# A change to a kernel

A Trainium2 kernel in raw Bass. Each change is traced through the code before it is run; then its result is given, and at the end why.

## The inputs

The reference program's inputs, by name, type and shape:

~~~text
x: float32 [8, 1024, 128]
adj: float32 [1024, 1024]
L0_gnn_W1: float32 [256, 128]
L0_gnn_b1: float32 [256]
L0_gnn_g1: float32 [256]
L0_gnn_be1: float32 [256]
L0_gnn_W2: float32 [128, 256]
L0_gnn_b2: float32 [128]
L0_gnn_g2: float32 [128]
L0_gnn_be2: float32 [128]
L1_gnn_W: float32 [128, 128]
L1_gnn_b_lin: float32 [128]
L1_gnn_b: float32 [128]
L2_gnn_W1: float32 [128, 128]
L2_gnn_b1: float32 [128]
L2_gnn_W2: float32 [128, 128]
L2_gnn_b2: float32 [128]
L3_gnn_W: float32 [128, 128]
L3_gnn_a: float32 [256, 1]
~~~

## The kernel

This version passes the check below. Parts that the changes do not touch are left out, as marked.

~~~python
from contextlib import ExitStack, contextmanager
import concourse.bass as bass
from concourse import mybir
ALU = mybir.AluOpType
ACT = mybir.ActivationFunctionType
F32 = mybir.dt.float32
BF16 = mybir.dt.bfloat16
AX_X = mybir.AxisListType.X
P = 128
N = 1024
NT = N // P
RETIRED = []
@contextmanager
def semaphore(nc, name):
# ... lines 15 to 21 left out
def load_adjacency(nc, S, adj, tag="0"):
    with semaphore(nc, "adj_loaded" + tag) as adj_loaded, nc.Block() as block:
# ... lines 24 to 29 left out
def build_constants(nc, S):
    with semaphore(nc, "filled") as filled, semaphore(nc, "selected") as selected, nc.Block() as block:
# ... lines 32 to 41 left out
def clear_reflectors(nc, S):
    with semaphore(nc, "v_cleared") as v_cleared, nc.Block() as block:
# ... lines 44 to 47 left out
def build_laplacian(nc, S, gcn=False):
    A, L, ident = S["adj"], S["L"], S["ident"]
    with ExitStack() as ctx:
        tag = "g" if gcn else "l"
        sem = lambda n: ctx.enter_context(semaphore(nc, tag + n))
        turned = [ctx.enter_context(nc.psum_tensor(f"{tag}lap_turned{k}", [P, 2, 512], F32)) for k in range(2)]
        drow = ctx.enter_context(nc.psum_tensor(tag + "lap_drow", [P, 2, 512], F32))
        st = ctx.enter_context(nc.sbuf_tensor(tag + "lap_stat", [P, 12, NT], F32))
        junk = ctx.enter_context(nc.sbuf_tensor(tag + "lap_junk", [P, N], F32))
        dg = ctx.enter_context(nc.sbuf_tensor(tag + "lap_diag", [P, NT, P], F32))
        rows, cols, diag, deg, root, rinv, tmp, half, pos, dd = (st[:, i, :] for i in range(10))
        tr_done, tr_copied, summed, deg_ready, root_ready, dg_ready, row_ready = map(
            sem, ("lap_tr_done", "lap_tr_copied", "lap_summed", "lap_deg_ready", "lap_root_ready", "lap_dg_ready", "lap_row_ready"))
        chain = sem("lap_chain")
# ... lines 62 to 73 left out
                last = nc.tensor.matmul(drow[:, t // 4, (t % 4) * P:(t % 4) * P + P], S["ones"][:, :], dg[:, t, :],
                                        start=True, stop=True)
# ... lines 76 to 128 left out
NB_P = 32
PADC = 5 * NB_P + 16
XC = N + 5 * NB_P + 1
FILL = {6: 8, 5: 10, 4: 10, 3: 10}
def tridiagonalise(nc, S):
    A, V, ident, ones = S["L"], S["V"], S["ident"], S["ones"]
    dB, eB, hinv = S["dB"], S["eB"], S["hinv"]
    with ExitStack() as ctx:
        sem = lambda n: ctx.enter_context(semaphore(nc, "tri_" + n))
        sb = lambda n, s, d=F32: ctx.enter_context(nc.sbuf_tensor("tri_" + n, s, d))
# ... lines 139 to 142 left out
        rowsum = sb("rowsum", [P, NT]); corr = sb("corr", [P, NT]); t1 = sb("t1", [P, NT]); qa = sb("qa", [P, NT]); q = sb("q", [P, NT])
        zS = sb("zS", [P, NB_P, NT]); BnS = sb("BnS", [P, NB_P, NT]); part = sb("part", [P, 1]); kp = sb("kp", [P, 1]); mu = sb("mu", [P, 1]); tiny = sb("tiny", [P, 1])
        sg = sb("sg", [P, 1]); rt = sb("rt", [P, 1]); S2 = sb("S2", [P, 1]); one_half = sb("one_half", [P, 2]); fl = sb("fl", [P, NB_P]); s4 = sb("s4", [P, NB_P, 2])
        pair = sb("pair", [P, NB_P, 2]); inv = sb("inv", [P, 2])
        prodb = sb("prodb", [P, NT * 2 * NB_P]); prodc = sb("prodc", [P, NT * 2 * NB_P]); tr = sb("tr", [P, NT * 32])
        Cw = sb("Cw", [P, NT, NB_P]); Hw = sb("Hw", [P, NB_P, NT]); Mw = sb("Mw", [P, NB_P, NT]); hot2 = sb("hot2", [P, NB_P]); half_M = sb("half_M", [P, NB_P, NT])
        eS = sb("eS", [P, NB_P]); tauS = sb("tauS", [P, NB_P]); dS = sb("dS", [P, NB_P]); dq = sb("dq", [P, NB_P]); kS = sb("kS", [P, NB_P]); DS = sb("DS", [P, N])
        low = sb("low", [P, P]); half = sb("half", [P, P])
# ... lines 151 to 154 left out
        pivot = lambda s: pbank[:, 2 * s:2 * s + 2]
        kappa = lambda s: kbank[:, s:s + 1]
        sigma_v = kbank[:, NB_P:NB_P + 1]
        names = ("x_ready", "norm_part", "norm_ready", "pivot_ready", "root_ready", "rows_ready", "coefs_ready", "mv_ready", "xm_ready", "inv_ready", "s4_ready",
                 "sM_ready", "vm_ready", "v_ready", "w_ready", "kappa_part", "kappa_ready", "z_ready", "c_ready", "Bn_ready", "pool_step", "chain",
                 "fl_ready", "Cf_ready", "sum_ready", "gx_ready", "t_ready", "vmc_ready", "zh_ready", "norm_again")
        handles = tuple(sem(n) for n in names)
        (x_ready, norm_part, norm_ready, pivot_ready, root_ready, rows_ready, coefs_ready, mv_ready, xm_ready, inv_ready, s4_ready,
         sM_ready, vm_ready, v_ready, w_ready, kappa_part, kappa_ready, z_ready, c_ready, Bn_ready, pool_step, chain,
         fl_ready, Cf_ready, sum_ready, gx_ready, t_ready, vmc_ready, zh_ready, norm_again) = handles
# ... lines 165 to 172 stand in the diff
        last_body = len(bodies) - 1
        few = lambda T: T <= 2
        norm_first = lambda T: T <= 3
        idle = lambda T: FILL.get(T, 0)
        def chunks(b):
            T = NT - b
            return [(m, c0, min(512, T * P - c0)) for m in range(T) for c0 in range(0, T * P, 512)]
        per_chunks = [len(chunks(bd[0])) if k != last_body else 0 for k, bd in enumerate(bodies)]
        count = [bd[2] for bd in bodies]
        chunks_before = [sum(per_chunks[i] * count[i] for i in range(k)) for k in range(len(bodies))]
        panels_before = [sum(count[:k]) for k in range(len(bodies))]
        xcol = lambda b: A[:, b:NT, XC:XC + 1].rearrange("p t o -> p (t o)")
        vcol = lambda b, s: A[:, b:NT, N + s:N + s + 1].rearrange("p t o -> p (t o)")
        wcol = lambda b, s: A[:, b:NT, N + NB_P + s:N + 3 * NB_P + s + 1:2 * NB_P]
        v_w = lambda b: A[:, b:NT, N:N + 2 * NB_P].rearrange("p t (f s) -> p t f s", f=2)
        w_v = lambda t, s: A[:, t, N + NB_P:N + 3 * NB_P].rearrange("p (f s) -> p f s", f=2)[:, :, 0:s]
        @block.gpsimd
        def _(pool):
# ... lines 191 to 199 left out
            for k, (b, it0, cnt, s0, s1) in enumerate(bodies):
                T = NT - b
                for it in range(cnt):
                    pool.wait_ge(window_ready, it + (panels_before[k] + 1))
                    for s in range(s0, s1):
# ... lines 205 to 220 left out
                        else:
# ... lines 222 to 225 left out
                            pool.wait_ge(pool_step, 3 * r + 2)
                            nc.gpsimd.tensor_tensor(Bc[:, b:NT], nB[:, b:NT], half_M[:, s, 0:T], ALU.mult).then_inc(pool_step, 1)
                        pool.wait_ge(vm_ready, r + 1)
                        nc.gpsimd.tensor_tensor(A[:, b:NT, N + s:N + s + 4 * NB_P + 1:2 * NB_P], vm[:, b:NT].unsqueeze(2).broadcast_to([P, T, 3]),
                                                Hw[:, s, 0:T].unsqueeze(2).broadcast_to([P, T, 3]), ALU.add).then_inc(v_ready, 1)
        @block.tensor
        def _(pe):
            def four(out, lhsT, rhs, start=True, stop=True):
# ... lines 234 to 250 stand in the diff
                                                        start=(t == 0), stop=(t == T - 1))
                            if t == T - 1:
# ... lines 253 to 267 stand in the diff
                            if r:
                                pe.wait_ge(w_ready, r)
                            four(rows(s), hot, w_v(b, s)).then_inc(rows_ready, 1)
                            for t in range(T):
                                last = four(coefs(s), A[:, b + t, XC:XC + 1].broadcast_to([P, 32]), w_v(b + t, s), start=(t == 0), stop=(t == T - 1))
                            last.then_inc(coefs_ready, 1)
                        for t in range(first, T):
# ... lines 275 to 288 left out
                        else:
                            pe.wait_ge(kappa_part, r + 1)
                            four(kappa(s), half[:, 0:32], kp[:, :]).then_inc(kappa_ready, 1)
                            four(c_sum, half[:, 0:32], kp[:, :], stop=False)
                        pe.wait_ge(z_ready, r + 1)
                        four(c_sum, hot2[:, s:s + 1].broadcast_to([P, 32]), zS[:, s, 0:1], start=False).then_inc(c_ready, 1)
                    if k == last_body:
                        continue
                    pe.wait_ge(w_ready, s1 - s0)
                    for f in range(2):
                        for t in range(T):
# ... lines 300 to 305 stand in the diff
                            pe.wait_ge(updated, it * per_chunks[k] + (chunks_before[k] + i - 2))
                        g = slice(2 * NB_P * (i % 2), 2 * NB_P * (i % 2 + 1))
                        nc.tensor.matmul(ring[i % 4][:, 0:w], PTa[g, (b + m) * P:(b + m + 1) * P], PTb[g, b * P + c0:b * P + c0 + w],
                                         start=True, stop=True).then_inc(prod_ready, 1)
            S_ = bodies[last_body][4] - bodies[last_body][3]
            pe.wait_ge(w_ready, S_)
# ... lines 312 to 341 stand in the diff
                        else:
                            act.wait_ge(fl_ready, r + 1)
                            nc.scalar.activation(Cf[:, b:NT], Cw[:, b:NT, s], ACT.Copy, scale=fl[:, s:s + 1]).then_inc(Cf_ready, 1)
                        act.wait_ge(inv_ready, r + 1)
                        act.wait_ge(xm_ready, r + 1)
                        nc.scalar.activation(vm[:, b:NT], xm[:, b:NT], ACT.Copy, scale=inv[:, 1:2]).then_inc(vm_ready, 1)
                        if few(T):
                            act.wait_ge(s4_ready, r + 1)
                            act.wait_ge(vm_ready, r + 1)
                            nc.scalar.activation(vmc[:, b:NT], vm[:, b:NT], ACT.Copy, scale=s4[:, s, 1:2]).then_inc(vmc_ready, 1)
# ... lines 352 to 370 stand in the diff
            dve.wait_ge(low_ready, 7)
            V_.memset(tiny[:, :], 1e-30).then_inc(start_ready, 1)
            V_.memset(one_half[:, 0:1], 1.0).then_inc(start_ready, 1)
            V_.memset(one_half[:, 1:2], 0.5).then_inc(start_ready, 1)
            V_.memset(DS[:, :], 0.0).then_inc(start_ready, 1)
            V_.memset(eB[:, :], 0.0).then_inc(start_ready, 1)
            V_.memset(hinv[:, :], 0.0).then_inc(saved, 1)
            dve.wait_ge(start_ready, 5)
            V_.tensor_copy(DS[:, 0:1], A[:, 0, 0:1]).then_inc(start_ready, 1)
            V_.tensor_scalar(xcol(0), A[:, :, 0:1].rearrange("p t o -> p (t o)"), 0.5, None, ALU.mult).then_inc(start_ready, 1)
# ... lines 381 to 408 stand in the diff
                        c3 = lambda a: a[:, b * 2 * NB_P:b * 2 * NB_P + T * 2 * s].rearrange("p (t f s) -> p t f s", f=2, s=s)
                        spread = lambda a: a.rearrange("p (f s) -> p f s", f=2).unsqueeze(1).broadcast_to([P, T, 2, s])
                        trc = tr[:, 0:T * 32].rearrange("p (t m) -> p t m", m=32)[:, :, 0]
                        tm = t1[:, act_t] if s else trc
# ... lines 413 to 442 stand in the diff
                                k_t = mark(ins)
                            else:
                                ins.then_inc(t_ready, 1)
                            dve.wait_ge(inv_ready, r + 1)
                            V_.scalar_tensor_tensor(out=gx[:, act_t], in0=X, scalar=inv[:, 0:1], in1=H_, op0=ALU.mult, op1=ALU.add).then_inc(gx_ready, 1)
                            if s:
                                after(k_t)
                                after(k_c)
                                V_.tensor_tensor(tm, trc, corr[:, act_t], ALU.add).then_inc(t_ready, 1)
                            dve.wait_ge(fl_ready, r + 1)
                            V_.scalar_tensor_tensor(out=s4[:, s, :], in0=one_half[:, :], scalar=inv[:, 0:1], in1=f1.broadcast_to([P, 2]), op0=ALU.mult, op1=ALU.mult).then_inc(s4_ready, 1)
                            dve.wait_ge(t_ready, r + 1)
                            kk = mark(V_.tensor_tensor(qa[:, act_t], tm, Mw[:, s, 0:T], ALU.mult))
# ... lines 456 to 464 left out
                            after(kk)
                            kk = mark(V_.scalar_tensor_tensor(out=q[:, act_t], in0=qa[:, act_t], scalar=c4h, in1=Bc[:, act_t], op0=ALU.mult, op1=ALU.add))
                            if s:
                                after(k_f)
                            V_.scalar_tensor_tensor(out=z, in0=tm, scalar=c4, in1=colf, op0=ALU.mult, op1=ALU.add).then_inc(z_ready, 1)
                            dve.wait_ge(kappa_ready, r + 1)
                            dve.wait_ge(vmc_ready, r + 1)
# ... lines 472 to 512 stand in the diff
                                after(k_c)
                                k_c = mark(V_.tensor_reduce(corr[:, act_t], c3(prodc), mybir.AxisListType.XY, ALU.add))
                            dve.wait_ge(inv_ready, r + 1)
                            if not s:
# ... lines 517 to 523 stand in the diff
                                after(k_t)
                            dve.wait_ge(s4_ready, r + 1)
                            V_.scalar_tensor_tensor(out=x3[:, act_t], in0=tm, scalar=c4, in1=gx[:, act_t], op0=ALU.mult, op1=ALU.mult,
                                                    accum_out=kp[:, 0:1]).then_inc(kappa_part, 1)
                            dve.wait_ge(sM_ready, r + 1)
                            kk = mark(V_.tensor_tensor(qa[:, act_t], tm, sM[:, act_t], ALU.mult))
                            dve.wait_ge(pool_step, 3 * r + 3)
                            V_.scalar_tensor_tensor(out=z, in0=tm, scalar=c4, in1=fB[:, act_t], op0=ALU.mult, op1=ALU.add).then_inc(z_ready, 1)
                            after(kk)
                            kk = mark(V_.tensor_tensor(q[:, act_t], qa[:, act_t], Bc[:, act_t], ALU.add))
                            dve.wait_ge(kappa_ready, r + 1)
                            dve.wait_ge(vm_ready, r + 1)
# ... lines 536 to 546 stand in the diff
                    kk = mark(V_.tensor_tensor(eS[:, s0:s1], pair[:, s0:s1, 1], fl[:, s0:s1], ALU.mult))
                    mark(V_.tensor_tensor(dq[:, f0:s1], zS[:, f0:s1, 0], BnS[:, f0:s1, 0], ALU.subtract))
                    if s0 == 0:
                        mark(V_.tensor_tensor(dq[:, 0:1], zS[:, 0, 0:1], Cw[:, b, 0:1], ALU.subtract))
                    kd = mark(V_.tensor_tensor(tauS[:, s0:s1], pair[:, s0:s1, 1], s4[:, s0:s1, 0], ALU.mult))
                    if few(T):
                        kd = mark(V_.tensor_tensor(kS[:, s0:s1], kappas, s4[:, s0:s1, 1], ALU.mult))
                        kappas = kS[:, s0:s1]
                    after(kk)
                    kk = mark(V_.tensor_tensor(eS[:, s0:s1], pivots, eS[:, s0:s1], ALU.subtract))
                    after(kd)
                    V_.scalar_tensor_tensor(out=dS[:, s0:s1], in0=kappas, scalar=2.0, in1=dq[:, s0:s1], op0=ALU.mult, op1=ALU.subtract).then_inc(panel_done, 1)
# ... lines 559 to 572 stand in the diff
                        V_.tensor_tensor(a, a, ring[i % 4][:, 0:w], ALU.add).then_inc(updated, 1)
                    dve.wait_ge(saved, pn * 4 + 5)
            b = NT - 1
            L_ = NB_P - 1
            c3 = prodb[:, 0:2 * L_].rearrange("p (f s) -> p f s", f=2)
            dve.wait_ge(rows_ready, L_)
            dve.wait_ge(x_ready, L_)
            dve.wait_ge(w_ready, L_)
            dve.wait_ge(saved, 4 * sum(count) + 1)
            V_.tensor_tensor(c3, v_w(b)[:, 0, :, 0:L_], rows(L_).rearrange("p (f s) -> p f s", f=2), ALU.mult).then_inc(last_ready, 1)
            dve.wait_ge(last_ready, 1)
            V_.tensor_reduce(rowsum[:, b:NT], c3, mybir.AxisListType.XY, ALU.add).then_inc(last_ready, 1)
            dve.wait_ge(last_ready, 2)
            V_.tensor_tensor(DS[:, N - 1:N], Cw[:, b, NB_P - 1:NB_P], rowsum[:, b:NT], ALU.add).then_inc(last_ready, 1)
            V_.scalar_tensor_tensor(out=part[:, 0:1], in0=A[:, b, XC:XC + 1], scalar=2.0, in1=ident[:, P - 1:P], op0=ALU.mult, op1=ALU.mult)
# ... lines 588 to 594 stand in the diff
            dve.wait_ge(last_ready, 7)
EPS = 1e-5
NB = 8
D = 128
GR = NB * NT
def flat(ap):
    return ap.rearrange("p a c -> p (a c)")
def norm_relu(nc, S, tag):
    x, h = S["x"], S["h"]
    with ExitStack() as ctx:
        sem = lambda n: ctx.enter_context(semaphore(nc, f"ln{tag}_" + n))
        sb = lambda n, s: ctx.enter_context(nc.sbuf_tensor(f"ln{tag}_" + n, s, F32))
        tot = sb("tot", [P, GR]); mean = sb("mean", [P, GR]); ss = sb("ss", [P, GR]); var = sb("var", [P, GR])
        root = sb("root", [P, GR]); inv = sb("inv", [P, GR]); sq = sb("sq", [P, 2, NT, D])
        chain, centred, squared, summed, var_ready, root_ready = map(
            sem, ("chain", "centred", "squared", "summed", "var_ready", "root_ready"))
# ... lines 611 to 652 left out
def load_rows(nc, S, x):
    with semaphore(nc, "x_loaded") as x_loaded, nc.Block() as block:
# ... lines 655 to 659 left out
def store_rows(nc, S, out):
    with semaphore(nc, "out_stored") as out_stored, nc.Block() as block:
# ... lines 662 to 666 left out
def gcn_layer(nc, S, prm):
    x, h, aT = S["x"], S["h"], S["aT"]
    F2, CH, NC = 2, 512, 2 * NB
    with ExitStack() as ctx:
        sem = lambda n: ctx.enter_context(semaphore(nc, "gcn_" + n))
        sb = lambda n, s: ctx.enter_context(nc.sbuf_tensor("gcn_" + n, s, F32))
# ... lines 673 to 676 left out
        inv = sb("inv", [P, F2]); sc = sb("sc", [P, F2]); bi = sb("bi", [P, F2])
# ... lines 678 to 704 left out
                nc.tensor.transpose(psT[0][:, f, :], w1[:, f, :], S["ident"][:, :]).then_inc(w_turned, 1)
                nc.tensor.transpose(psT[0][:, 2 + f, :], w2[:, f * P:(f + 1) * P], S["ident"][:, :]).then_inc(w_turned, 1)
# ... lines 707 to 731 left out
                    last = nc.tensor.transpose(psT[i % 2][:, s, :], z[:, 0, i * CH + s * P:i * CH + (s + 1) * P], S["ident"][:, :])
# ... lines 733 to 737 left out
        def _(act):
# ... lines 739 to 741 left out
            with act.Fori(0, NB) as b:
# ... lines 743 to 746 left out
                for c in range(2):
                    for f in range(F2):
                        act.wait_ge(z_done, 4 * b + (2 * c + f + 5))
                        nc.scalar.activation(z[:, f, bass.ds(b * N + c * CH, CH)], psZ[2 * c + f][:, :], ACT.Identity,
                                             bias=vec[:, 0, f:f + 1]).then_inc(z_copied, 1)
# ... lines 752 to 811 left out
def attention_layer(nc, S, prm, dot):
    x, h, adj, ident = S["x"], S["h"], S["adj"], S["ident"]
    tag = "dot_" if dot else "gat_"
    T = NT
    ALL = NB * T
    with ExitStack() as ctx:
        sem = lambda n: ctx.enter_context(semaphore(nc, tag + n))
        sb = lambda n, s: ctx.enter_context(nc.sbuf_tensor(tag + n, s, F32))
# ... lines 820 to 823 left out
        tiny = sb("tiny", [P, 1]); mx = sb("mx", [P, NT]); nm = sb("nm", [P, NT]); sm = sb("sm", [P, NT]); ri = sb("ri", [P, NT]); s1 = sb("s1", [P, 2, NT]); s2 = sb("s2", [P, 2, N])
# ... lines 825 to 848 left out
        def _(pe):
# ... lines 850 to 852 left out
            def part(b, what):
# ... lines 854 to 889 left out
            def turn(G):
                pe.wait_ge(ex_ready, G + 1)
                for k in range(2):
                    if G:
                        pe.wait_ge(p_copied, 2 * G - 1 + k)
                    for u in range(4):
                        last = nc.tensor.transpose(psP[k][:, u * P:(u + 1) * P], pr[:, G % 2, (4 * k + u) * P:(4 * k + u + 1) * P], ident[:, :])
                    last.then_inc(p_turned, 1)
# ... lines 898 to 918 left out
        def _(act):
            def part(b, what):
# ... lines 921 to 960 left out
        def _(dve):
# ... lines 962 to 966 left out
                V.tensor_scalar(rep[:, :], S["ones"][:, :], cols[:, 1:2], None, ALU.mult).then_inc(rep_ready, 1)
# ... lines 968 to 974 left out
            def part(b, what):
# ... lines 976 to 985 left out
            def process(G):
# ... lines 987 to 997 left out
                else:
# ... lines 999 to 1003 left out
                    V.tensor_tensor_reduce(out=st, in0=m[:, :], in1=adj[:, t, :], scale=1.0, scalar=-3e38, op0=ALU.add, op1=ALU.max,
                                           accum_out=mx[:, t:t + 1]).then_inc(z_read, 1)
# ... lines 1006 to 1026 left out
def spectral_layer(nc, S, prm):
    x, h, U, UT = S["x"], S["h"], S["U"], S["UT"]
    with ExitStack() as ctx:
        sem = lambda n: ctx.enter_context(semaphore(nc, "spec_" + n))
        sb = lambda n, s: ctx.enter_context(nc.sbuf_tensor("spec_" + n, s, F32))
# ... lines 1032 to 1118 left out
                    last = nc.tensor.transpose(pst[t % 4][:, s // 4, (s % 4) * P:(s % 4 + 1) * P], src[:, s, t * P:(t + 1) * P], S["ident"][:, :])
# ... lines 1120 to 1130 left out
def back_transform(nc, S):
    V_, U = S["V"], S["U"]
    with ExitStack() as ctx:
        sem = lambda n: ctx.enter_context(semaphore(nc, "bt_" + n))
        sb = lambda n, s: ctx.enter_context(nc.sbuf_tensor("bt_" + n, s, F32))
# ... lines 1136 to 1140 left out
        rooted, scaled, gram_done, tri_ready, chain, mm, cp, vt_done, vt_copied, c_done, c_copied, u_done, u_sub, sel = (sem(k) for k in names)
        ident = S["ident"]
# ... lines 1143 to 1213 left out
            V.tensor_tensor(c1[:, :], c1[:, :], S["hinv"][:, :], ALU.mult).then_inc(rooted, 1)
# ... lines 1215 to 1251 left out
    dB, eB, nep, ne2p, lam, ident = S["dB"], S["eB"], S["nep"], S["ne2p"], S["lam"], S["ident"]
# ... lines 1253 to 1255 left out
    W = B * PTS
# ... lines 1257 to 1263 left out
        sem = lambda n: ctx.enter_context(semaphore(nc, "ev_" + n))
# ... lines 1265 to 1277 left out
        turned = ctx.enter_context(nc.psum_tensor("ev_turned", [P, 512], F32))[:, 0:NT]
        pairs = [ctx.enter_context(nc.psum_tensor(f"ev_pairs{k}", [P, 512], F32)) for k in range(2)]
        spread = [ctx.enter_context(nc.psum_tensor(f"ev_spread{k}", [P, 512], F32))[:, 0:ROWS * W] for k in range(2)] + [bank[:, 0:ROWS * W] for bank in pairs]
# ... lines 1281 to 1420 left out
                    def mark(ins):
                        nonlocal k
                        k += 1
                        ins.then_inc(chain, 1)
                        return k
                    def after(m):
                        dve.wait_ge(chain, m)
# ... lines 1428 to 1510 left out
        sem = lambda n: ctx.enter_context(semaphore(nc, "vec_" + n))
# ... lines 1512 to 1530 left out
        eS = sb("eS", [P, J]); thr = sb("thr", [P, J]); m1 = sb("m1", [P, 4]); prodS = sb("prodS", [P, 16]); one16 = sb("one16", [P, 16])
        chain, tables, gamma_ready, abs_ready, right_ready, right_scaled, z_ready, norm_ready, root_ready, factor_ready, scaled = map(
            sem, ("chain", "tables", "gamma_ready", "abs_ready", "right_ready", "right_scaled", "z_ready", "norm_ready", "root_ready", "factor_ready", "scaled"))
# ... lines 1534 to 1561 left out
            def mark(ins):
                n[0] += 1
                ins.then_inc(chain, 1)
                return n[0]
            def after(m):
                dve.wait_ge(chain, m)
# ... lines 1568 to 1824 left out
        S = {"ident": sb("ident", [P, P]), "ident16": sb("ident16", [P, P], BF16), "ones": sb("ones", [P, P]), "deg": sb("deg", [P, NT]),
             "x": sb("x", [P, GR, D])}
# ... lines 1827 to 1900 left out
~~~

## The check

Each version is built for the chip and then run in the instruction-level simulator with its race detector on. The run must end, and the outputs must be finite and agree with the reference within bounds. A version can fail by a data race, a semaphore race, a deadlock, NaN or inf, wrong values, a read of memory that it has not written, or a refusal by the build. The simulator fills memory that was never written with NaN and refuses most reads of bytes that still belong to an earlier tile.

## Change 1, to the kernel above

~~~diff
--- before.py
+++ after.py
@@ -165,8 +165,8 @@
         numbers = sorted(h.num for h in handles)
         starts = [i for i, v in enumerate(numbers) if i == 0 or numbers[i - 1] != v - 1]
         step_ranges = [range(numbers[i], numbers[j - 1] + 1) for i, j in zip(starts, starts[1:] + [len(numbers)])]
-        panel_done, saved, window_ready, turned, turned_copied, prod_ready, updated, start_ready, low_ready, last_ready = map(
-            sem, ("panel_done", "saved", "window_ready", "turned", "turned_copied", "prod_ready", "updated", "start_ready", "low_ready", "last_ready"))
+        panel_done, saved, window_ready, turned, turned_copied, prod_ready, updated, start_ready, low_ready, last_ready, tables_ready, first_part, first_norm, first_root, last_norm = map(
+            sem, ("panel_done", "saved", "window_ready", "turned", "turned_copied", "prod_ready", "updated", "start_ready", "low_ready", "last_ready", "tables_ready", "first_part", "first_norm", "first_root", "last_norm"))
         block = ctx.enter_context(nc.Block())
         LP = P // NB_P
         bodies = [(b, p, 1, 1 if b == p == 0 else 0, NB_P - 1 if (b, p) == (NT - 1, LP - 1) else NB_P) for b in range(NT) for p in range(LP)]
@@ -234,17 +234,30 @@
                 for g in range(4):
                     last = nc.tensor.matmul(out[32 * g:32 * g + 32, :], lhsT, rhs, start=start, stop=stop)
                 return last
+            def first_step(k):
+                b, s = bodies[k][0], bodies[k][3]
+                pe.wait_ge(tables_ready, k + 1)
+                pe.wait_ge(first_part, k + 1)
+                four(pivot(s), Hw[:, s, 0:1].broadcast_to([P, 32]), A[:, b, XC - 1:XC + 1])
+                four(sigma_v, ones[:, 0:32], part[:, :]).then_inc(first_norm, 1)
+            def rows_updated(k, t):
+                if k == 0:
+                    return 1
+                m = bodies[k][0] + t - bodies[k - 1][0]
+                return 1 + chunks_before[k - 1] + sum(c[0] <= m for c in chunks(bodies[k - 1][0]))
             pe.wait_ge(low_ready, 7)
             for k, (b, it0, cnt, s0, s1) in enumerate(bodies):
                 T = NT - b
                 for it in range(cnt):
                     pn = it + panels_before[k]
-                    pe.wait_ge(window_ready, pn + 1)
-                    pe.wait_ge(updated, it * per_chunks[k] + (chunks_before[k] + 1))
+                    if k == 0:
+                        first_step(k)
                     for s in range(s0, s1):
                         r = s - s0
                         hot = Hw[:, s, 0:1].broadcast_to([P, 32])
                         def product(t):
+                            if r == 0:
+                                pe.wait_ge(updated, rows_updated(k, t))
                             for g in range(4):
                                 cols = A[:, b + t, b * P:N].rearrange("p (c m) -> p c m", m=P)[:, :, 32 * g:32 * g + 32]
                                 last = nc.tensor.matmul(y[32 * g:32 * g + 32, 0:T * 32], A[:, b + t, XC:XC + 1].broadcast_to([P, 32]), cols,
@@ -253,15 +266,17 @@
                                 last.then_inc(mv_ready, 1)
                         if r:
                             pe.wait_ge(x_ready, r)
-                        four(pivot(s), hot, A[:, b, XC - 1:XC + 1]).then_inc(pivot_ready, 1)
+                            four(pivot(s), hot, A[:, b, XC - 1:XC + 1]).then_inc(pivot_ready, 1)
                         first = T if T <= 2 else 1
                         if not few(T):
                             for t in range(first):
                                 product(t)
-                        pe.wait_ge(norm_part, r + 1)
-                        four(sigma, ones[:, 0:32], part[:, :]).then_inc(norm_ready, 1)
+                        if r:
+                            pe.wait_ge(norm_part, r)
+                            four(sigma, ones[:, 0:32], part[:, :]).then_inc(norm_ready, 1)
                         if few(T):
-                            four(sigma_v, ones[:, 0:32], part[:, :]).then_inc(norm_again, 1)
+                            if r:
+                                four(sigma_v, ones[:, 0:32], part[:, :]).then_inc(norm_again, 1)
                             for t in range(first):
                                 product(t)
                         if s:
@@ -300,6 +315,8 @@
                             last = nc.tensor.transpose(ring[2 * f + t // 4][:, (t % 4) * P:(t % 4) * P + P],
                                                        A[:, b + t, N + NB_P * f:N + NB_P * f + 4 * NB_P], ident[:, :])
                         last.then_inc(turned, 1)
+                    pe.wait_ge(panel_done, pn + 1)
+                    first_step(k + 1)
                     pe.wait_ge(turned_copied, pn * 2 + 2)
                     for i, (m, c0, w) in enumerate(chunks(b)):
                         if i >= 4:
@@ -312,30 +329,39 @@
             pe.wait_ge(x_ready, S_)
             four(rows(NB_P - 1), Hw[:, NB_P - 1, 0:1].broadcast_to([P, 32]), w_v(NT - 1, NB_P - 1)).then_inc(rows_ready, 1)
             pe.wait_ge(last_ready, 4)
-            four(sigma, ones[:, 0:32], part[:, :]).then_inc(norm_ready, 1)
+            four(sigma, ones[:, 0:32], part[:, :]).then_inc(last_norm, 1)
             for c in range(2):
                 last = nc.tensor.matmul(ring[2 + c][:, :], ones[:, :], DS[:, c * 512:(c + 1) * 512], start=True, stop=True)
-            last.then_inc(norm_ready, 1)
+            last.then_inc(last_norm, 1)
         @block.scalar
         def _(act):
+            def tables(k):
+                rows_ = slice(bodies[k][1] * NB_P, (bodies[k][1] + 1) * NB_P)
+                nc.scalar.activation(Hw[:, :, 0], ident[:, rows_], ACT.Copy)
+                nc.scalar.activation(hot2[:, :], ident[:, rows_], ACT.Copy, scale=0.5)
+                nc.scalar.activation(Mw[:, :, 0], low[:, rows_], ACT.Copy)
+                nc.scalar.activation(half_M[:, :, 0], low[:, rows_], ACT.Copy, scale=0.5).then_inc(tables_ready, 1)
+            def first_root_of(k):
+                act.wait_ge(first_norm, k + 1)
+                nc.scalar.activation(mu[:, :], sigma_v, ACT.Sqrt, bias=tiny[:, :]).then_inc(first_root, 1)
             act.wait_ge(low_ready, 7)
+            act.wait_ge(start_ready, 7)
             for k, (b, it0, cnt, s0, s1) in enumerate(bodies):
                 T = NT - b
                 for it in range(cnt):
                     pn = it + panels_before[k]
                     r0 = it * NB_P + it0 * NB_P
                     i0 = it * NB_P + (b * P + it0 * NB_P)
+                    if k == 0:
+                        tables(k)
+                        first_root_of(k)
                     act.wait_ge(updated, it * per_chunks[k] + (chunks_before[k] + 1))
-                    act.wait_ge(saved, pn * 4 + 1)
-                    nc.scalar.activation(Hw[:, :, 0], ident[:, bass.ds(r0, NB_P)], ACT.Copy)
-                    nc.scalar.activation(hot2[:, :], ident[:, bass.ds(r0, NB_P)], ACT.Copy, scale=0.5)
-                    nc.scalar.activation(Mw[:, :, 0], low[:, bass.ds(r0, NB_P)], ACT.Copy)
-                    nc.scalar.activation(half_M[:, :, 0], low[:, bass.ds(r0, NB_P)], ACT.Copy, scale=0.5)
                     nc.scalar.activation(Cw[:, b:NT, :], A[:, b:NT, bass.ds(i0, NB_P)], ACT.Copy).then_inc(window_ready, 1)
                     for s in range(s0, s1):
                         r = s - s0
-                        act.wait_ge(norm_ready, r + 1)
-                        nc.scalar.activation(mu[:, :], sigma, ACT.Sqrt, bias=tiny[:, :]).then_inc(root_ready, 1)
+                        if r:
+                            act.wait_ge(norm_ready, r)
+                            nc.scalar.activation(mu[:, :], sigma, ACT.Sqrt, bias=tiny[:, :]).then_inc(root_ready, 1)
                         if not few(T):
                             act.wait_ge(s4_ready, r + 1)
                             nc.scalar.activation(sM[:, b:NT], half_M[:, s, 0:T], ACT.Copy, scale=s4[:, s, 0:1]).then_inc(sM_ready, 1)
@@ -352,19 +378,22 @@
                             tm = t1[:, b:NT] if s else tr[:, 0:T * 32].rearrange("p (t m) -> p t m", m=32)[:, :, 0]
                             act.wait_ge(t_ready, r + 1)
                             nc.scalar.activation(zh[:, b:NT], tm, ACT.Copy, scale=s4[:, s, 1:2]).then_inc(zh_ready, 1)
-                    act.wait_ge(panel_done, pn + 1)
                     W = s1 - s0
                     j0 = i0 + (s0 - 1)
-                    nc.scalar.activation(V[:, b:NT, bass.ds(j0, W)], A[:, b:NT, N + s0:N + s1], ACT.Copy).then_inc(saved, 1)
-                    nc.scalar.activation(eB[:, bass.ds(j0, W)], eS[:, s0:s1], ACT.Copy, scale=2.0).then_inc(saved, 1)
-                    nc.scalar.activation(hinv[:, bass.ds(j0, W)], tauS[:, s0:s1], ACT.Copy).then_inc(saved, 1)
-                    nc.scalar.activation(DS[:, bass.ds(i0 + s0, W)], dS[:, s0:s1], ACT.Copy).then_inc(saved, 1)
                     if k != last_body:
+                        act.wait_ge(w_ready, W)
+                        tables(k + 1)
                         act.wait_ge(turned, pn * 2 + 1)
                         for h in range((T + 3) // 4):
                             w = min(4, T - 4 * h) * P
                             last = nc.scalar.activation(PTa[:, (b + 4 * h) * P:(b + 4 * h) * P + w], ring[h][:, 0:w], ACT.Copy)
                         last.then_inc(turned_copied, 1)
+                        first_root_of(k + 1)
+                    act.wait_ge(panel_done, pn + 1)
+                    nc.scalar.activation(V[:, b:NT, bass.ds(j0, W)], A[:, b:NT, N + s0:N + s1], ACT.Copy).then_inc(saved, 1)
+                    nc.scalar.activation(eB[:, bass.ds(j0, W)], eS[:, s0:s1], ACT.Copy, scale=2.0).then_inc(saved, 1)
+                    nc.scalar.activation(hinv[:, bass.ds(j0, W)], tauS[:, s0:s1], ACT.Copy).then_inc(saved, 1)
+                    nc.scalar.activation(DS[:, bass.ds(i0 + s0, W)], dS[:, s0:s1], ACT.Copy).then_inc(saved, 1)
         @block.vector
         def _(dve):
             V_ = nc.vector
@@ -381,28 +410,48 @@
             dve.wait_ge(start_ready, 7)
             dve.wait_ge(saved, 1)
             V_.tensor_tensor(A[:, 0, XC:XC + 1], A[:, 0, XC:XC + 1], low[:, 0:1], ALU.mult).then_inc(updated, 1)
+            links = 0
+            def mark(ins):
+                nonlocal links
+                links += 1
+                ins.then_inc(chain, 1)
+                return links
+            def after(m):
+                dve.wait_ge(chain, m)
+            def norm(b, ready):
+                X = xcol(b)
+                V_.tensor_tensor_reduce(out=x2[:, b:NT], in0=X, in1=X, scale=1.0, scalar=0.0, op0=ALU.mult, op1=ALU.add,
+                                        accum_out=part[:, 0:1]).then_inc(ready, 1)
+            def first_pair(k):
+                b, s = bodies[k][0], bodies[k][3]
+                f1 = fl[:, s:s + 1]
+                dve.wait_ge(first_root, k + 1)
+                kk = mark(V_.reciprocal(rt[:, :], mu[:, :]))
+                k_sg = mark(V_.tensor_scalar(sg[:, :], pivot(s)[:, 1:2], 0.0, -0.5, ALU.is_ge, ALU.add))
+                after(kk)
+                kk = mark(V_.scalar_tensor_tensor(out=S2[:, :], in0=rt[:, :], scalar=sigma_v, in1=mu[:, :], op0=ALU.mult, op1=ALU.add))
+                ins = V_.tensor_scalar(f1, pivot(s)[:, 1:2], pivot(s)[:, 1:2], sigma_v, ALU.mult, ALU.is_lt)
+                if few(NT - b):
+                    ins.then_inc(fl_ready, 1)
+                elif s:
+                    mark(ins)
+                else:
+                    ins.then_inc(Bn_ready, 1)
+                after(kk)
+                after(k_sg)
+                kk = mark(V_.scalar_tensor_tensor(out=pair[:, s, :], in0=S2[:, :].broadcast_to([P, 2]), scalar=sg[:, :], in1=pivot(s), op0=ALU.mult, op1=ALU.add))
+                after(kk)
+                V_.reciprocal(inv[:, :], pair[:, s, :]).then_inc(inv_ready, 1)
+            dve.wait_ge(updated, 1)
+            norm(0, first_part)
+            first_pair(0)
             for k, (b, it0, cnt, s0, s1) in enumerate(bodies):
                 T = NT - b
                 act_t = slice(b, NT)
                 for it in range(cnt):
                     pn = it + panels_before[k]
-                    links = 0
-                    def mark(ins):
-                        nonlocal links
-                        links += 1
-                        ins.then_inc(chain, 1)
-                        return links
-                    def after(m):
-                        dve.wait_ge(chain, m)
-                    dve.wait_ge(window_ready, pn + 1)
-                    def norm(r):
-                        if r:
-                            dve.wait_ge(x_ready, r)
-                        X = xcol(b)
-                        V_.tensor_tensor_reduce(out=x2[:, act_t], in0=X, in1=X, scale=1.0, scalar=0.0, op0=ALU.mult, op1=ALU.add,
-                                                accum_out=part[:, 0:1]).then_inc(norm_part, 1)
-                    if norm_first(T):
-                        norm(0)
+                    if k == 0:
+                        dve.wait_ge(window_ready, 1)
                     for s in range(s0, s1):
                         r = s - s0
                         X = xcol(b); H_ = Hw[:, s, 0:T]; z = zS[:, s, 0:T]
@@ -413,30 +462,31 @@
                         f1 = fl[:, s:s + 1]; c4 = s4[:, s, 0:1]; c4h = s4[:, s, 1:2]
                         if few(T):
                             pre = r + 1 if s0 else r
-                            dve.wait_ge(pivot_ready, r + 1)
-                            k_sg = mark(V_.tensor_scalar(sg[:, :], pivot(s)[:, 1:2], 0.0, -0.5, ALU.is_ge, ALU.add))
-                            dve.wait_ge(norm_again, r + 1)
-                            V_.tensor_scalar(f1, pivot(s)[:, 1:2], pivot(s)[:, 1:2], sigma_v, ALU.mult, ALU.is_lt).then_inc(fl_ready, 1)
-                            dve.wait_ge(root_ready, r + 1)
-                            kk = mark(V_.reciprocal(rt[:, :], mu[:, :]))
-                            if s:
-                                dve.wait_ge(rows_ready, pre)
-                                k_b = mark(V_.tensor_tensor(c3(prodb), v_w(b)[:, :, :, 0:s], spread(rows(s)), ALU.mult))
-                            after(kk)
-                            kk = mark(V_.scalar_tensor_tensor(out=S2[:, :], in0=rt[:, :], scalar=sigma_v, in1=mu[:, :], op0=ALU.mult, op1=ALU.add))
-                            if s:
-                                dve.wait_ge(coefs_ready, pre)
-                                k_c = mark(V_.tensor_tensor(c3(prodc), v_w(b)[:, :, :, 0:s], spread(coefs(s)), ALU.mult))
-                            after(kk)
-                            after(k_sg)
-                            kk = mark(V_.scalar_tensor_tensor(out=pair[:, s, :], in0=S2[:, :].broadcast_to([P, 2]), scalar=sg[:, :], in1=pivot(s), op0=ALU.mult, op1=ALU.add))
-                            if s:
-                                after(k_b)
-                                V_.tensor_reduce(rowsum[:, act_t], c3(prodb), mybir.AxisListType.XY, ALU.add).then_inc(sum_ready, 1)
-                                after(k_c)
-                                k_c = mark(V_.tensor_reduce(corr[:, act_t], c3(prodc), mybir.AxisListType.XY, ALU.add))
-                            after(kk)
-                            V_.reciprocal(inv[:, :], pair[:, s, :]).then_inc(inv_ready, 1)
+                            if r:
+                                dve.wait_ge(pivot_ready, r)
+                                k_sg = mark(V_.tensor_scalar(sg[:, :], pivot(s)[:, 1:2], 0.0, -0.5, ALU.is_ge, ALU.add))
+                                dve.wait_ge(norm_again, r)
+                                V_.tensor_scalar(f1, pivot(s)[:, 1:2], pivot(s)[:, 1:2], sigma_v, ALU.mult, ALU.is_lt).then_inc(fl_ready, 1)
+                                dve.wait_ge(root_ready, r)
+                                kk = mark(V_.reciprocal(rt[:, :], mu[:, :]))
+                                if s:
+                                    dve.wait_ge(rows_ready, pre)
+                                    k_b = mark(V_.tensor_tensor(c3(prodb), v_w(b)[:, :, :, 0:s], spread(rows(s)), ALU.mult))
+                                after(kk)
+                                kk = mark(V_.scalar_tensor_tensor(out=S2[:, :], in0=rt[:, :], scalar=sigma_v, in1=mu[:, :], op0=ALU.mult, op1=ALU.add))
+                                if s:
+                                    dve.wait_ge(coefs_ready, pre)
+                                    k_c = mark(V_.tensor_tensor(c3(prodc), v_w(b)[:, :, :, 0:s], spread(coefs(s)), ALU.mult))
+                                after(kk)
+                                after(k_sg)
+                                kk = mark(V_.scalar_tensor_tensor(out=pair[:, s, :], in0=S2[:, :].broadcast_to([P, 2]), scalar=sg[:, :], in1=pivot(s), op0=ALU.mult, op1=ALU.add))
+                                if s:
+                                    after(k_b)
+                                    V_.tensor_reduce(rowsum[:, act_t], c3(prodb), mybir.AxisListType.XY, ALU.add).then_inc(sum_ready, 1)
+                                    after(k_c)
+                                    k_c = mark(V_.tensor_reduce(corr[:, act_t], c3(prodc), mybir.AxisListType.XY, ALU.add))
+                                after(kk)
+                                V_.reciprocal(inv[:, :], pair[:, s, :]).then_inc(inv_ready, 1)
                             dve.wait_ge(mv_ready, r + 1)
                             ins = V_.transpose(tr[:, 0:T * 32], y[:, 0:T * 32])
                             if s:
@@ -472,41 +522,40 @@
                             after(kk)
                             V_.scalar_tensor_tensor(out=X, in0=vmc[:, act_t], scalar=kappa(s), in1=q[:, act_t], op0=ALU.mult, op1=ALU.subtract).then_inc(x_ready, 1)
                             if s + 1 < s1:
-                                norm(r + 1)
+                                dve.wait_ge(x_ready, r + 1)
+                                norm(b, norm_part)
                             dve.wait_ge(c_ready, r + 1)
                             dve.wait_ge(v_ready, r + 1)
                             V_.scalar_tensor_tensor(out=wcol(b, s), in0=vcol(b, s).unsqueeze(2).broadcast_to([P, T, 2]), scalar=c_sum, in1=z.unsqueeze(2).broadcast_to([P, T, 2]),
                                                     op0=ALU.mult, op1=ALU.subtract).then_inc(w_ready, 1)
                         else:
-                            if not norm_first(T):
-                                norm(r)
-                            dve.wait_ge(pivot_ready, r + 1)
-                            k_sg = mark(V_.tensor_scalar(sg[:, :], pivot(s)[:, 1:2], 0.0, -0.5, ALU.is_ge, ALU.add))
-                            def turn():
-                                dve.wait_ge(mv_ready, r + 1)
-                                return mark(V_.transpose(tr[:, 0:T * 32], y[:, 0:T * 32]))
-                            dve.wait_ge(root_ready, r + 1)
-                            kk = mark(V_.reciprocal(rt[:, :], mu[:, :]))
+                            if r:
+                                if not norm_first(T):
+                                    dve.wait_ge(x_ready, r)
+                                    norm(b, norm_part)
+                                dve.wait_ge(pivot_ready, r)
+                                k_sg = mark(V_.tensor_scalar(sg[:, :], pivot(s)[:, 1:2], 0.0, -0.5, ALU.is_ge, ALU.add))
+                                dve.wait_ge(root_ready, r)
+                                kk = mark(V_.reciprocal(rt[:, :], mu[:, :]))
                             if s:
                                 dve.wait_ge(rows_ready, r + 1 if s0 else r)
                                 k_b = mark(V_.tensor_tensor(c3(prodb), v_w(b)[:, :, :, 0:s], spread(rows(s)), ALU.mult))
-                            after(kk)
-                            kk = mark(V_.scalar_tensor_tensor(out=S2[:, :], in0=rt[:, :], scalar=sigma, in1=mu[:, :], op0=ALU.mult, op1=ALU.add))
-                            ins = V_.tensor_scalar(f1, pivot(s)[:, 1:2], pivot(s)[:, 1:2], sigma, ALU.mult, ALU.is_lt)
-                            if s:
-                                mark(ins)
-                            else:
-                                ins.then_inc(Bn_ready, 1)
+                            if r:
+                                after(kk)
+                                kk = mark(V_.scalar_tensor_tensor(out=S2[:, :], in0=rt[:, :], scalar=sigma, in1=mu[:, :], op0=ALU.mult, op1=ALU.add))
+                                mark(V_.tensor_scalar(f1, pivot(s)[:, 1:2], pivot(s)[:, 1:2], sigma, ALU.mult, ALU.is_lt))
                             if s:
                                 after(k_b)
                                 k_b = mark(V_.tensor_reduce(rowsum[:, act_t], c3(prodb), mybir.AxisListType.XY, ALU.add))
-                            after(kk)
-                            kk = mark(V_.scalar_tensor_tensor(out=pair[:, s, :], in0=S2[:, :].broadcast_to([P, 2]), scalar=sg[:, :], in1=pivot(s), op0=ALU.mult, op1=ALU.add))
+                            if r:
+                                after(kk)
+                                kk = mark(V_.scalar_tensor_tensor(out=pair[:, s, :], in0=S2[:, :].broadcast_to([P, 2]), scalar=sg[:, :], in1=pivot(s), op0=ALU.mult, op1=ALU.add))
                             if s:
                                 dve.wait_ge(coefs_ready, r + 1 if s0 else r)
                                 k_c = mark(V_.tensor_tensor(c3(prodc), v_w(b)[:, :, :, 0:s], spread(coefs(s)), ALU.mult))
-                            after(kk)
-                            V_.reciprocal(inv[:, :], pair[:, s, :]).then_inc(inv_ready, 1)
+                            if r:
+                                after(kk)
+                                V_.reciprocal(inv[:, :], pair[:, s, :]).then_inc(inv_ready, 1)
                             if s:
                                 after(k_b)
                                 V_.tensor_tensor(BnS[:, s, 0:T], Cw[:, act_t, s], rowsum[:, act_t], ALU.add).then_inc(Bn_ready, 1)
@@ -517,7 +566,8 @@
                                 dve.wait_ge(Bn_ready, r + 1)
                             V_.tensor_scalar(c4, inv[:, 0:1], f1, None, ALU.mult).then_inc(s4_ready, 1)
                             k_t = mark(V_.scalar_tensor_tensor(out=gx[:, act_t], in0=X, scalar=inv[:, 0:1], in1=H_, op0=ALU.mult, op1=ALU.add))
-                            k_t = turn()
+                            dve.wait_ge(mv_ready, r + 1)
+                            k_t = mark(V_.transpose(tr[:, 0:T * 32], y[:, 0:T * 32]))
                             after(k_t)
                             if s:
                                 k_t = mark(V_.tensor_tensor(tm, trc, corr[:, act_t], ALU.add))
@@ -536,11 +586,15 @@
                             after(kk)
                             V_.scalar_tensor_tensor(out=X, in0=vm[:, act_t], scalar=kappa(s), in1=q[:, act_t], op0=ALU.mult, op1=ALU.subtract).then_inc(x_ready, 1)
                             if norm_first(T) and s + 1 < s1:
-                                norm(r + 1)
+                                dve.wait_ge(x_ready, r + 1)
+                                norm(b, norm_part)
                             dve.wait_ge(c_ready, r + 1)
                             dve.wait_ge(v_ready, r + 1)
                             V_.scalar_tensor_tensor(out=wcol(b, s), in0=vcol(b, s).unsqueeze(2).broadcast_to([P, T, 2]), scalar=c_sum, in1=z.unsqueeze(2).broadcast_to([P, T, 2]),
                                                     op0=ALU.mult, op1=ALU.subtract).then_inc(w_ready, 1)
+                    if k != last_body:
+                        dve.wait_ge(x_ready, s1 - s0)
+                        norm(bodies[k + 1][0], first_part)
                     kappas = kbank[:, s0:s1]
                     pivots = pbank[:, 2 * s0:2 * s1].rearrange("p (s o) -> p s o", o=2)[:, :, 1]
                     f0 = max(s0, 1)
@@ -559,14 +613,17 @@
                     if k == last_body:
                         continue
                     after(kk)
-                    dve.wait_ge(x_ready, s1 - s0)
+                    dve.wait_ge(panel_done, pn + 1)
                     dve.wait_ge(turned, pn * 2 + 2)
                     for h in range((T + 3) // 4):
                         w = min(4, T - 4 * h) * P
                         last = V_.tensor_copy(PTb[:, (b + 4 * h) * P:(b + 4 * h) * P + w], ring[2 + h][:, 0:w])
                     last.then_inc(turned_copied, 1)
+                    dve.wait_ge(tables_ready, pn + 2)
                     for numbers_ in step_ranges:
                         dve.sem_clear(numbers_)
+                    links = 0
+                    first_pair(k + 1)
                     for i, (m, c0, w) in enumerate(chunks(b)):
                         dve.wait_ge(prod_ready, it * per_chunks[k] + (chunks_before[k] + i + 1))
                         a = A[:, b + m, b * P + c0:b * P + c0 + w]
@@ -588,7 +645,7 @@
             dve.wait_ge(last_ready, 3)
             V_.tensor_tensor(DS[:, :].rearrange("p (t m) -> p t m", m=P), DS[:, :].rearrange("p (t m) -> p t m", m=P), ident[:, :].unsqueeze(1).broadcast_to([P, NT, P]),
                              ALU.mult).then_inc(last_ready, 1)
-            dve.wait_ge(norm_ready, L_ + 2)
+            dve.wait_ge(last_norm, 2)
             V_.tensor_copy(eB[:, N - 2:N - 1], sigma).then_inc(last_ready, 1)
             V_.tensor_copy(dB[:, 0:512], ring[2][:, :]).then_inc(last_ready, 1)
             V_.tensor_copy(dB[:, 512:N], ring[3][:, :]).then_inc(last_ready, 1)
~~~

### Trace

1. The diff in order.
 - Semaphores: `tables_ready`, `first_part`, `first_norm`, `first_root`, `last_norm` are added after `handles`, so outside `step_ranges`.
 - PE: `first_step(k)` writes `pivot(s)` in `pbank` and `sigma_v` in `kbank`. `rows_updated` gives a row-wise wait on `updated`. The waits on `window_ready` and on the full `updated` go. `norm_part`, `pivot_ready`, `norm_ready`, `norm_again` count from r=1.
 - PE panel end: `panel_done` wait and `first_step(k + 1)` before the products. The tail uses `last_norm`.
 - ACT: `tables(k)`, `first_root_of(k)`; the `saved` wait goes; the four saves move after the `PTa` copy.
 - DVE: `mark`/`after` are hoisted; `norm`, `first_pair`; early norm for the next panel; waits on `panel_done` and `tables_ready` before the clear; `first_pair(k + 1)` before the updates.

2. Start, k=0 (s0=1, s1=32). ACT waits `low_ready` 7 and `start_ready` 7. The latter has five memsets plus two further increments, 7 in all, so `tiny` is written before the Sqrt. `tables(0)` gives `tables_ready`=1. DVE raises `updated` to 1, waits for it, and `norm(0, first_part)` gives 1. PE waits for both and raises `first_norm` to 1; ACT raises `first_root` to 1. Each wait names the value its producer reaches.

3. Later counts: does one slip? After panel k, `tables(k + 1)` brings `tables_ready` to k+2, and DVE waits `pn + 2`, the same number. `first_step(k + 1)` waits k+2 on both semaphores. With 32 bodies, the last such call is from k=30 and gives 32; k=31 skips it on every engine. Within a panel, r=1 waits 1 where it waited 2 before, and the r=0 producer is gone too. `few` panels still get `fl_ready`=1 from `first_pair`, and other panels with s=0 get `Bn_ready`=1.

4. Can `sem_clear` meet a pending wait or increment? Before it, DVE has `panel_done`, `turned` 2pn+2 and `tables_ready` pn+2. `turned` follows PE's `w_ready` wait; `tables_ready` follows ACT's `w_ready` wait, so both engines have left the step waits. Pool's printed final action per step is `v_ready`, which DVE waited for before the last w. DVE's own chain ends at `panel_done`. The clear is ordered after them.

5. Can anyone use an old value after the clear, since PE lost its `window_ready` wait? For k>0, r=0, PE's first step action is `product(0)`, waiting `1 + chunks_before[k-1] + count`, with count at least 1. That increment is issued by DVE after the clear. ACT waits for all chunks and Pool waits for `window_ready`, which ACT raises after that. `first_pair` itself marks after `links = 0`, so chain values 1 to 5 match the cleared semaphore.

6. Row counts. k=1 has b=0 after b=0, T=8: two chunks per row (512 + 512). For t=0 the wait is 1+0+2=3; for t=7 it is 17, all 16 chunks. At k=4 the previous body is k=3, b=0, and b becomes 1: t=0 gives m=1, so four chunks, covering rows 0 and 1. A middle case, b=5 to b=5, T=3: one chunk per row, width 384; t=1 waits for two. In k=31, the previous T=1 gives one chunk. `product(t)` reads row `b + t` only, and its x column `XC` is outside the updated columns. No row is read early.

7. Does `tables(k + 1)` overwrite inputs in use? `w_ready` W follows `c_ready`, hence PE's reads of `hot` and `hot2`, and `v_ready`, hence Pool's reads of `Hw` and `half_M`. DVE's reads of `Mw` and `H_` precede the final w. Panel-end arithmetic reads `Cw`, not `Hw` or `Mw`. The slice `p*32:(p+1)*32` equals the old `bass.ds(r0, NB_P)`.

8. `first_step(k + 1)` and PSUM. `pivots` and `kappas` are read by DVE before or at the instruction raising `panel_done`, and PE waits for that. ACT reads `sigma_v` after `first_norm`; DVE reads it after `first_root`, so the two readers do not overlap. PE meanwhile writes `ring`. Could `pbank` or `kbank` share a `ring` bank? The old code already let PE transpose into `ring` during DVE's panel-end reads of both, which needs distinct banks. At k=0, rows and coefs can be written under `first_pair`'s reads; the unchanged few branch already overlaps the same pairs. The Trainium skill's PSUM page says engines collide on bank and quadrant, and these are separated by that evidence.

9. Does the early `y` product collide with DVE's reads of `ring[i % 4]`? Formerly PE waited for all updates. Now `product(0)` may run beside them. `y`'s allocation is in the omitted lines 151 to 154; no printed line aliases it to `ring`, so this remains the residual risk.

10. `first_pair` buffers: `inv`, `pair`, `fl`, `S2`, `rt`, `sg` have their last old readers before `panel_done` or `w_ready`. `mu` is rewritten by ACT after `first_norm`, itself after `panel_done`. `part` is rewritten after the last step's norm was consumed by PE. The f1 mark at k=0 is link 4, and `after(5)` covers it before c4.

11. Saves moved later. They read `eS`, `tauS`, `dS` and v columns. DVE waits `saved` 4pn+5 before entering the next steps. Pool's new v write follows `vm_ready` and `window_ready`, raised by ACT behind those saves; the skill's PSUM page gives ScalarE a strict FIFO and completion-time increments. `hinv`'s memset was awaited by DVE before anything raising `panel_done`.

12. `Cw` without DVE's window wait for k>0: a non-few s=0 step waits `sM_ready`, raised by ACT behind the `Cw` copy, and Pool's `pool_step` before z. For few, z takes `colf`, whose lines are omitted; ACT's `Cf` copy with `Cf_ready` follows `Cw`, and `dq` reads `Cw` much later. s≥1 follows completed ACT work.

13. Deadlock: DVE reaches `panel_done` without needing PE's next step; PE then raises `first_norm`, ACT (already through `turned` and its copy) raises `first_root`, DVE continues to updates. PE's products need `turned_copied` 2pn+2, both increments issued before `first_pair`. ACT's late saves wait for `panel_done`, behind `first_root_of(k + 1)` in ACT's queue. No cycle.

14. The counts, clears and buffer reuse close. The riskiest new access is PE's r=0 `product(t)` during updates, closed for A by `pe.wait_ge(updated, rows_updated(k, t))`; the unseen bank of `y` and the few-branch `colf` leave some doubt. The forecast is a pass.

Verdict before the run: it passes the check (chance of passing: 82 in 100).

### Result

The version failed with a data race.

~~~text
RaceCondition: Single-core race (core 0)
READ(tri_Cw) without proper synchronization with prior op WRITE(tri_Cw) which is Activation instruction #2921, but this READ is only synchronized with Activation instructions through #2916.
Prior Instruction I-95411 : ACT Activation wait:S[tri_updated]>=237 out=[dt.float32@tri_Cw_set+192:[[256, 128], [1, 64]]] in=[dt.float32@L_set+7968:[[9600, 128], [1200, 2], [1, 32]], 0, 1, 0] func=ActivationFunctionType.Copy  update:S[tri_window_ready]++1
Current Instruction I-95413 : ACT Activation wait:S[tri_fl_ready]>=1 out=[dt.float32@tri_Cf_set+6:[[8, 128], [1, 2]]] in=[dt.float32@tri_Cw_set+192:[[256, 128], [32, 2]], 0, dt.float32@tri_fl_set:[[32, 128], [1, 1]], 0] func=ActivationFunctionType.Copy  update:S[tri_Cf_ready]++1
~~~

## Trying a fix

I-95411 is ACT's `Cw` copy of k=24 (b=6, T=2), the first `few` body: its wait 237 is `chunks_before` 236 plus 1. I-95413 is the `Cf` copy at s=0, which reads that `Cw` after only `fl_ready` 1. ACT's queue order does not make its write visible to its own later read. Before the change DVE waited for `window_ready` before raising `fl_ready`. Now `first_pair(k + 1)` raises `fl_ready` before the updates, and the wait under `if k == 0:` serves only panel 0. The `Cf` copy must wait for `window_ready` pn+1; placing the wait there leaves `first_pair` early. It may be that DVE lost the same order, and whether a left-out line after the `qa` product reads `Cw` is not seen here, so DVE's few branch gets that wait before those lines.

~~~diff
--- before.py
+++ after.py
@@ -367,4 +367,6 @@
                             nc.scalar.activation(sM[:, b:NT], half_M[:, s, 0:T], ACT.Copy, scale=s4[:, s, 0:1]).then_inc(sM_ready, 1)
                         else:
+                            if r == 0:
+                                act.wait_ge(window_ready, pn + 1)
                             act.wait_ge(fl_ready, r + 1)
                             nc.scalar.activation(Cf[:, b:NT], Cw[:, b:NT, s], ACT.Copy, scale=fl[:, s:s + 1]).then_inc(Cf_ready, 1)
@@ -500,4 +502,6 @@
                                 after(k_c)
                                 V_.tensor_tensor(tm, trc, corr[:, act_t], ALU.add).then_inc(t_ready, 1)
+                            if r == 0:
+                                dve.wait_ge(window_ready, pn + 1)
                             dve.wait_ge(fl_ready, r + 1)
                             V_.scalar_tensor_tensor(out=s4[:, s, :], in0=one_half[:, :], scalar=inv[:, 0:1], in1=f1.broadcast_to([P, 2]), op0=ALU.mult, op1=ALU.mult).then_inc(s4_ready, 1)
~~~

`window_ready` lies outside `step_ranges` and gains one per panel, so pn+1 names exactly this panel's copy, whose increment needs only updates that DVE has already issued. Neither wait can close a cycle, and the next increment comes after both. Steps with r above 0 follow r=0 in ACT and DVE. All 24 earlier bodies ran clean; the remaining risk is another lost order in the few panels, the tail or the left-out lines. Chance of passing: 84 in 100.

The patched version passed the check.

The run confirms that with both waits the program meets the check; the patched version was not run on a chip. ACT's wait before the `Cf` copy cures the reported fault. DVE's wait rests on a guess at left-out lines and was not tested alone, so neither its need nor "DVE lost the same order" is proven. It can hold DVE's first `s4` and `qa` of a few panel behind the window copy; the hoisted work otherwise stays.

## Why change 1 failed

The message itself shows the rule for ScalarE: issue order on that engine does not order its read after its own write. DVE's wait for every panel's window copy used to supply that order. The Trainium skill's VectorE page reports stale same-engine reads, including a ScalarE accumulator output used as the next `scale`. Its ScalarE page has back-to-back ACTIVATEs overlapping by about 93 ns. Stale data on a chip is possible; this pair was not run there.

The trace in hindsight. Step 12 went wrong. It asked the right question about the lost window wait, then closed the few branch with "ACT's `Cf` copy with `Cf_ready` follows `Cw`", taking ScalarE program order for completion. Both copies are printed, and so is `ins.then_inc(fl_ready, 1)` in `first_pair`, so the gap could be seen by reading.

Step 14 kept a doubt about `colf`, which step 12 had raised over DVE's reader, while the failing reader was ACT itself.

Step 11 is a different case. Pool's v write waits for `window_ready`, raised when the later `Cw` copy completes, and the message's "through #2916" counts such a wait as covering the earlier ScalarE instructions too. No message reports that pair, and the patched version leaves those lines as they are.

Step 5 miscounts the chain. After a clear, s0 is 0, so f1 goes to `fl_ready` or `Bn_ready` and `first_pair` makes four marks. Five is right only at k=0. This is harmless.

To carry over. When a step's work is hoisted ahead of a wait its semaphore used to carry, recheck every reader that relied on that semaphore, including a reader on the writer's own engine, where issue order does not show that the write has finished.
